# A change to a kernel

A Trainium2 kernel in raw Bass for eight cores. Each change is traced through the code before it is run; then its result is given, and at the end why.

## The inputs

From the reference program:

~~~python
kernel_name = 'mk_decoder_preln_d1_seqx_r8_2d7449'
~~~

The reference program's inputs, by name, type and shape, before any split over the cores:

~~~text
x: float32 [2, 256, 512]
ctx_4096: float32 [2, 512, 512]
L0_attn_norm_w: float32 [512]
L0_attn_in_proj_w: float32 [18560, 512]
L0_attn_conv_w: float32 [10240, 4]
L0_attn_conv_b: float32 [10240]
L0_attn_dt_bias: float32 [128]
L0_attn_A_log: float32 [128]
L0_attn_Dp: float32 [128]
L0_attn_gnorm_w: float32 [8192]
L0_attn_out_proj_w: float32 [512, 8192]
L0_xattn_x1_scale: float32 [1]
L0_xattn_x1_zp: float32 [1]
L0_xattn_x2_scale: float32 [1]
L0_xattn_x2_zp: float32 [1]
L0_ffn_W_up: float32 [512, 512]
L0_ffn_gate_w: float32 [4, 512]
L0_ffn_expert_bias: float32 [4]
L0_ffn_lora_A: float32 [4, 8, 512]
L0_ffn_lora_B: float32 [4, 512, 8]
~~~

## The kernel

This version passes the check below. Parts that the changes do not touch are left out, as marked.

~~~python
from contextlib import ExitStack
import numpy as np
import concourse.bass as bass
from concourse import mybir
P = 128
D_MODEL = 512
HALF = D_MODEL // 2
KT = D_MODEL // P
SEQS, SEQ = 2, 256
CORES = 8
OWN = SEQS * SEQ // CORES
WIN = SEQ
HIST = WIN - OWN
GROUPS = 8
LAST = GROUPS - 1
WARM_UP = 44
FIRST_WARM_UP = 46
SECOND_WARM_UP = 8
GCH = 1024
PAIRS = GCH // P
BLOCK = GCH // 2
HB = 8
HD = 64
DUO = 4 * HD
DUOS = PAIRS // 2
SLOTS = 1 + DUOS
TILES = 1 + PAIRS
WRING = 5
HRAW = 6
QRAW = 5
TAPS = 4
CONVS = 2 + PAIRS
EPS = 1e-5
EXPERTS, RANK = 4, 8
LORA = EXPERTS * RANK
NZ = LORA + EXPERTS
ROUND = float(2 ** 23)
MID = 128.0
MINUS = -1e30
ATANH = (0.33333208142790355, 0.2001076362138231, 0.1400090260932672, 0.14005993539252168)
# ... lines 41 to 43 left out
ACT = mybir.ActivationFunctionType
ALU = mybir.AluOpType
AX_X = mybir.AxisListType.X
def past(eng, s, count):
    if count > 0:
        eng.wait_ge(s, count)
class Steps:
    def __init__(self, sem, names):
        self.sem, self.names, self.made = sem, list(names), 0
    def did(self, ins, name):
        assert self.names[self.made] == name, (self.names[self.made], name)
        self.made += 1
        ins.then_inc(self.sem, 1)
    def until(self, name):
        return self.sem, self.names.index(name) + 1
def decoder_program(nc, x_win, dead_in, w_hid, w_bc, w_gate, w_dt, small_tab, d_tab, gn_tab, w_out, ctx_in, w_up, w_z, lora_b, acs_rows, out):
    with ExitStack() as stack:
        def sem(name):
            return stack.enter_context(nc.semaphore(name))
        top = [(nc.sbuf_base + 63) // 64 * 64]
        def put(name, shape, dt=F32, at=top):
            size = int(np.prod(shape[1:])) * (2 if dt == BF16 else 4)
            t = nc.alloc_sbuf_tensor_at(name, shape, dt, offset=at[0])
            at[0] += (size + 31) // 32 * 32
            return t
# ... lines 69 to 116 left out
        acc = put("acc", [OWN, D_MODEL], at=early)
        n_t = put("n_t", [OWN, D_MODEL], at=early)
        col = put("col", [OWN, D_MODEL], at=early)
# ... lines 120 to 148 left out
        lvl2 = put("lvl2", [P, KT, D_MODEL], BF16)
        wz = put("wz", [P, KT, NZ])
        lb = put("lb", [LORA + 1, D_MODEL])
        up_sum = put("up_sum", [P, D_MODEL])
        z_sum = put("z_sum", [P, NZ])
        ones_bf = put("ones_bf", [P, OWN], BF16)
        inv = put("inv", [P, 3])
        shift = put("shift", [P, 2])
        s12 = put("s12", [P, 4])
        unround = put("unround", [P, 1])
        lvl1_t = put("lvl1_t", [P, KT, OWN], BF16)
        rsum = put("rsum", [OWN, 1])
        stat2 = put("stat2", [OWN, 2, 6])
        mv2 = put("mv2", [OWN, 2, 2])
        var2 = put("var2", [OWN, 2])
        rstd2 = put("rstd2", [OWN, 2])
        aff = put("aff", [OWN, 3])
        n_tt = put("n_tt", [P, KT, OWN])
        logits = put("logits", [OWN, EXPERTS])
        lmax = put("lmax", [OWN, 1])
        hit = put("hit", [OWN, EXPERTS])
        turn = put("turn", [OWN, EXPERTS])
        zm = put("zm", [OWN, LORA + 1])
        zm_t = put("zm_t", [LORA + 1, OWN])
        acc_w = put("acc_w", [P, HALF])
        rstd_w = put("rstd_w", [P, 1])
        res = put("res", [P, HALF])
        assert top[0] <= nc.sbuf_usable_end, (top[0], nc.sbuf_usable_end)
        def bank(name):
            return stack.enter_context(nc.psum_tensor(name, [P, 512], F32))
        ps_p = [bank("ps_p0"), bank("ps_p1")]
        ps_t = [bank("ps_t0"), bank("ps_t1")]
        ps_g, ps_s, ps_d, ps_o = bank("ps_g"), bank("ps_s"), bank("ps_d"), bank("ps_o")
# ... lines 182 to 244 left out
        out_added = sem("out_added")
        scales = Steps(sem("scales"), ("turn0", "turn1", "turn2", "turn3", "unround", "ones",
                                       "inv0", "inv1", "ninv0", "shift0", "shift1", "s", "s_shift1", "s_shift2", "s_both"))
        ctx_scaled = sem("ctx_scaled")
        ctx_rounded = sem("ctx_rounded")
        lvl2_made = sem("lvl2_made")
        pe_tail = Steps(sem("pe_tail"), ("col", "joined", "w_sums", "up_sums", "lvl1_turned0", "lvl1_turned1", "row", "x", "acc_turned", "acc_spread",
                                         "z", "rstd_spread", "zm_turned", "ffn"))
        act_tail = Steps(sem("act_tail"), ("acc", "affine0", "affine1", "lvl1_kept0", "lvl1_kept1", "nt_kept", "acc_w",
                                           "up_sums"))
        pool_sums = Steps(sem("pool_sums"), ("up1", "z1", "up2", "z2", "up3", "z3"))
        pool_tail = Steps(sem("pool_tail"), ("rstd0", "acc_col", "rstd1"))
        vec_tail = Steps(sem("vec_tail"), (
            "col", "stats0", "aggr0", "var0", "naff", "aff0", "aff1", "lvl10", "lvl11", "wz", "rsum", "acc_row", "acc",
            "stats1", "aggr1", "var1", "nmean", "logits", "lmax", "hit", "first", "zm", "rstd_w", "zm_t", "res"))
        def has(g):
            return 0 <= g < GROUPS
        def slot(g, d):
            return SLOTS * g + 1 + d
        def slots(body, start=0):
            for g in range(start, GROUPS + 2):
                for i in range(SLOTS):
                    body(g, i, SLOTS * g + i)
        def tiles_of(k):
            g, i = divmod(k, SLOTS)
            if not has(g):
                return ()
            return (TILES * g,) if i == 0 else (TILES * g + 2 * i - 1, TILES * g + 2 * i)
        def raw_of(n):
            g, t = divmod(n, TILES)
            if t == 0:
                return bc_raw[:, g % 2, 0, :], bc_in[g % 2], 16 * (g // 2 + 1)
            m = DUOS * g + (t - 1) // 2
            return hid_raw[:, m % HRAW, (t - 1) % 2, :], hid_in[m % HRAW], 16 * (m // HRAW + 1)
        def turn_bank(g, at):
            return ps_t[at % 2]
        DUO3, BC, DUO0, DUO1, YT, DUO2 = range(6)
        block = stack.enter_context(nc.Block())
        @block.sync
        def _(sp):
            def load_bc(g):
                past(sp, proj_made, slot(g - 2, -1) + 1)
                sp.dma_start(bc_raw[:, g % 2], w_bc[g]).then_inc(bc_in[g % 2], 16)
            def load_hid(g, d):
                m = DUOS * g + d
                before, part = divmod(m - HRAW, DUOS)
                past(sp, w_lo_made, TILES * before + 1 + 2 * (part + 1))
                sp.dma_start(hid_raw[:, m % HRAW], w_hid[m]).then_inc(hid_in[m % HRAW], 16)
            def load_gate(g):
                first = KT * g + QRAW - KT
                gate_blocks(first, min(first + KT, KT * GROUPS))
            def gate_blocks(first, end):
                for n in range(first, end):
                    past(sp, gate_projected, n - QRAW + 1)
                    sp.dma_start(gate_raw[:, n % QRAW], w_gate[n]).then_inc(gate_in[n % QRAW], 16)
            def load_wo(g):
                first = 4 * g + QRAW - 4
                wo_blocks(first, min(first + 4, 4 * GROUPS))
            def wo_blocks(first, end):
                for n in range(first, end):
                    past(sp, out_made, n - QRAW + 1)
                    sp.dma_start(wo_raw[:, n % QRAW], w_out[n]).then_inc(wo_in[n % QRAW], 16)
            def load_rows(g):
                past(sp, diff_made, g - 1)
                for b in range(2):
                    src = acs_rows[2 * g + b:2 * g + b + 1].to_broadcast([OWN, HB, OWN])
                    sp.dma_start(rows[b * OWN:(b + 1) * OWN, g % 2], src).then_inc(rows_in[g % 2], 16)
# ... lines 312 to 340 left out
            for g in range(1, GROUPS + 1):
# ... lines 342 to 357 left out
                if g == 4:
                    for dst, src in ((wup[:], w_up), (wz[:], w_z), (lb[0:LORA], lora_b)):
                        sp.dma_start(dst, src).then_inc(ffn_in, 16)
            sp.wait_ge(*vec_tail.until("res"))
            sp.dma_start(out[:, 0:HALF], res[0:OWN]).then_inc(stored, 16)
            sp.wait_ge(stored, 32)
        @block.gpsimd
        def _(pool):
# ... lines 366 to 373 left out
            pool_pre.did(nc.gpsimd.memset(osum[:], 0.0), "zero_osum")
            pool.wait_ge(*pool_pre.until("zero_osum"))
            for ap, name in ((ident, "ident"), (ident_bf, "ident_bf")):
                pool_pre.did(nc.gpsimd.affine_select(out=ap[:], in_=ap[:], compare_op=ALU.not_equal, fill=1.0, base=0,
                                                     pattern=[[-1, P]], channel_multiplier=1), name)
            for n, base in enumerate((0, OWN, -OWN)):
                pool_pre.did(nc.gpsimd.affine_select(out=pair[:], in_=pair[:], compare_op=ALU.not_equal, fill=1.0,
                                                     base=base, pattern=[[-1, P]], channel_multiplier=1), f"pair{n}")
                pool.wait_ge(*pool_pre.until(f"pair{n}"))
            pool_pre.did(nc.gpsimd.affine_select(out=upper[:], in_=upper[:], compare_op=ALU.is_ge, fill=0.0, base=0,
                                                 pattern=[[1, P]], channel_multiplier=-1), "upper")
            pool.wait_ge(*pool_pre.until("upper"))
            for b in range(2):
                own = slice(b * OWN, (b + 1) * OWN)
                pool_pre.did(nc.gpsimd.tensor_copy(causal[own, :], upper[own, own]), f"causal{b}")
                pool.wait_ge(*pool_pre.until(f"causal{b}"))
            for b in range(2):
                pool.wait_ge(*vec_pre.until(f"ms{b}"))
                pool_pre.did(nc.gpsimd.tensor_tensor(rms[:, b:b + 1], ms_e[:, b:b + 1], half_f[:, 0:1], ALU.pow),
                             f"scale{b}")
            pool.wait_ge(*vec_pre.until("var"))
            pool_pre.did(nc.gpsimd.tensor_tensor(rstd_t[:], var_e[:], half_f[:, 0:1], ALU.pow), "rstd")
            def low_parts(k):
                for n in tiles_of(k):
                    pool.wait_ge(w_hi_made, n + 1)
                    nc.gpsimd.tensor_tensor(w_lo[:, n % WRING, :], raw_of(n)[0], w_hi[:, n % WRING, :].bitcast(F32),
                                            ALU.subtract).then_inc(w_lo_made, 1)
            def own_differences(g):
                if g:
                    pool.wait_ge(rows_in[g % 2], 32 * ((g + 1) // 2))
                    pool.wait_ge(cb_mixed, g)
                    nc.gpsimd.tensor_tensor(dec[:], rows[:, g % 2],
                                            acs_col[:, g, :].unsqueeze(2).to_broadcast([P, HB, OWN]), ALU.subtract
                                            ).then_inc(diff_made, 1)
                if g == 0:
                    pool.wait_ge(late_tabs_in, 16 * 3)
                past(pool, mix_made, g)
                nc.gpsimd.tensor_tensor(skip[:], pair[:, 0:OWN].unsqueeze(1).to_broadcast([P, HB, OWN]),
                                        d_all[:, g, :].unsqueeze(2).to_broadcast([P, HB, OWN]), ALU.mult
                                        ).then_inc(skip_made, 1)
            def steps_mixed(g):
                pool.wait_ge(cb_mixed, g + 1)
                nc.gpsimd.tensor_tensor(mix[:], mix[:], dt_col[:, g, :].unsqueeze(2).to_broadcast([P, HB, OWN]),
                                        ALU.mult).then_inc(dt_mixed, 1)
            def skip_mixed(g):
                pool.wait_ge(dt_mixed, g + 1)
                pool.wait_ge(skip_made, g + 1)
                nc.gpsimd.tensor_tensor(mix[:], mix[:], skip[:], ALU.add).then_inc(mix_made, 1)
            def group_norm(g):
                pool.wait_ge(ss_kept, g + 1)
                past(pool, out_added, g)
                nc.gpsimd.tensor_tensor(rstd_g[:], ss_g[:], half_f[:, 0:1], ALU.pow).then_inc(rstd_made, 1)
            def weight_sums(k):
                if k == 1:
                    pool.wait_ge(ffn_in, 48)
                else:
                    pool.wait_ge(*pool_sums.until(f"z{k - 1}"))
                for name, to, w in (("up", up_sum, wup), ("z", z_sum, wz)):
                    so_far = w[:, 0, :] if k == 1 else to[:]
                    pool_sums.did(nc.gpsimd.tensor_tensor(to[:], so_far, w[:, k, :], ALU.add), f"{name}{k}")
            def residual():
                pool.wait_ge(w_lo_made, 5)
                pool.wait_ge(*vec_pre.until("ln1"))
                pool_pre.did(nc.gpsimd.tensor_tensor(osum[OWN:P, :], xt[OWN:P, 1, :], ln[OWN:P, 1, :], ALU.add),
                             "residual")
                pool.wait_ge(*pool_pre.until("residual"))
            low_parts(0)
            low_parts(1)
            def step(g, i, k):
                if i == 0 and has(g - 1):
                    steps_mixed(g - 1)
                    skip_mixed(g - 1)
                low_parts(k + 2)
                if k == 0:
                    residual()
                if i == 0:
                    if has(g - 2):
                        group_norm(g - 2)
                if i == (2 if g else 3) and has(g):
                    own_differences(g)
                if g == LAST - 1 and i > 1:
                    weight_sums(i - 1)
            slots(step)
            pool.wait_ge(rstd_made, GROUPS)
            for n in range(2):
                pool.wait_ge(*vec_tail.until(f"var{n}"))
                pool_tail.did(nc.gpsimd.tensor_tensor(rstd2[:, n:n + 1], var2[:, n:n + 1], half_f[0:OWN, 0:1], ALU.pow),
                              f"rstd{n}")
                if n == 0:
                    pool.wait_ge(*vec_tail.until("col"))
                    pool.wait_ge(*act_tail.until("acc"))
                    pool_tail.did(nc.gpsimd.tensor_tensor(acc[:], acc[:], col[:], ALU.add), "acc_col")
        @block.scalar
        def _(act):
            act.dma_start(xt[:, 1], x_win[P:2 * P]).then_inc(x_in[1], 16)
            act.dma_start(small[:], small_tab).then_inc(small_in, 16)
            act.dma_start(dead_row[:], dead_in).then_inc(dead_row_in, 16)
            act.wait_ge(*pool_pre.until("half"))
            act_pre.did(nc.scalar.activation(warm[:], half_f[:], ACT.Exp), "warm")
            def high_part(n):
                raw, loaded, count = raw_of(n)
                act.wait_ge(loaded, count)
                if n >= WRING:
                    g, t = divmod(n - WRING, TILES)
                    act.wait_ge(proj_made, slot(g, -1 if t == 0 else (t - 1) // 2) + 1)
                nc.scalar.activation(w_hi[:, n % WRING, :], raw, ACT.Copy).then_inc(w_hi_made, 1)
            def high_parts(k):
                for n in tiles_of(k):
                    high_part(n)
# ... lines 483 to 507 left out
            def tanh_conv(i, k):
                act.wait_ge(conved, 6 * (k + 1))
                n = WIN + OWN if i == 0 else 2 * WIN
                nc.scalar.activation(ps_p[k % 2][:, 0:n], cacc[:, k % 2, 0:n], ACT.Tanh).then_inc(conv_tanh, 1)
            def keep_cb_old(g):
                act.wait_ge(cb_made, g + 1)
                past(act, yold_made, g)
                nc.scalar.copy(cb_old[:].rearrange("j t i -> j (t i)"), ps_t[BC % 2][:, 0:2 * OWN]
                               ).then_inc(cb_old_made, 1)
            def decay(g):
                act.wait_ge(diff_made, g + 1)
                nc.scalar.activation(dec[:], dec[:], ACT.Relu, scale=-1.0).then_inc(fall_made, 1)
                act.wait_ge(fall_made, g + 1)
                nc.scalar.activation(dec[:], dec[:], ACT.Exp, scale=-1.0).then_inc(decay_made, 1)
            def tanh_gate(g):
                act.wait_ge(gate_projected, KT * (g + 1))
                past(act, gate_made, g)
                nc.scalar.activation(thg[:], ps_g[:], ACT.Tanh, scale=0.5).then_inc(gate_tanh, 1)
            def squares(g):
                for j in range(2 if g == LAST else 1):
                    act.wait_ge(yg_made, g + 1 + j)
                    past(act, ss_summed, g)
                    c = slice(j * DUO, (j + 1) * DUO) if g == LAST else slice(0, BLOCK)
                    nc.scalar.activation(ysq[:, c], yg[:, c], ACT.Square, accum_out=ssq[:, j:j + 1]
                                         ).then_inc(ssq_made, 1)
            def context_scaled(k):
                if k == 0:
                    act.wait_ge(*scales.until("s_both"))
                    act.wait_ge(ctx_loaded, 16)
                nc.scalar.activation(ctx_raw[:, k], ctx_raw[:, k], ACT.Relu, scale=inv[:, 1:2], bias=cst[:, 3:4]
                                     ).then_inc(ctx_scaled, 1)
            def context_levels(k):
                act.wait_ge(ctx_rounded, k + 1)
                nc.scalar.activation(lvl2[:, k], ctx_raw[:, k], ACT.Identity, bias=unround[:, 0:1]
                                     ).then_inc(lvl2_made, 1)
# ... lines 543 to 559 left out
            def step_falls():
                act.wait_ge(*vec_pre.until("dt"))
                act.wait_ge(*act_pre.until("neg_a"))
                act_pre.did(nc.scalar.activation(ac_h[:], dt_h[:], ACT.Copy, scale=neg_a[:, 0:1]), "ac")
                act_pre.did(nc.scalar.activation(colsrc[:, 1], dt_h[:, HIST:WIN].unsqueeze(1).to_broadcast([P, 2, OWN]),
                                                 ACT.Copy), "dt_twice")
            def old_factors():
                act.wait_ge(*pe_pre.until("tables"))
                turned_f = [ps_s[:, j * P:(j + 1) * P].rearrange("t (g d h) -> t g d h", d=DUOS, h=4) for j in range(3)]
                act_pre.did(nc.scalar.copy(f_tab[:, :, :, 0, :], turned_f[0]), "tab_f0")
                for b in range(2):
                    duos = slice(2 * b, 2 * b + 2)
                    act_pre.did(nc.scalar.copy(f_tab[:, :, duos, 1, :], turned_f[1 + b][:, :, duos, :]), f"tab_f{b + 1}")
# ... lines 573 to 588 left out
            def step(g, i, k):
                if k == 0:
                    step_sizes()
                if has(g):
                    tap(g, i, k)
                if k == 0:
                    step_squares()
                    high_parts(2)
                if k:
                    high_parts(k + 2)
                if k == SLOTS - 1:
                    decay(0)
                if k == 2:
                    factors()
                if k == 3:
                    old_factors()
                    own_columns()
                if i == 2 and has(g):
                    keep_cb_old(g)
                if i == 3 and 2 <= g <= KT + 1:
                    context_scaled(g - 2)
                if i == 3 and has(g - 1):
                    squares(g - 1)
                if i == 4 and 2 <= g <= KT + 1:
                    context_levels(g - 2)
                if has(g):
                    tanh_conv(i, k)
                if i == 3 and 0 < g < LAST:
                    tanh_gate(g)
                if i == 3 and has(g) and g:
                    decay(g)
                if i == 3 and g == LAST:
                    tanh_gate(g)
                if k == SLOTS:
                    tanh_gate(0)
                if k == 1:
                    step_falls()
            slots(step)
            act.wait_ge(*vec_tail.until("stats0"))
            act_tail.did(nc.scalar.copy(acc[:], ps_p[0][0:OWN, :]), "acc")
            act.wait_ge(*vec_tail.until("aff1"))
            for j in range(2):
                c = slice(j * HALF, (j + 1) * HALF)
                act_tail.did(nc.scalar.activation(n_t[:, c], ps_p[0][0:OWN, c], ACT.Relu, scale=aff[:, 0:1],
                                                  bias=aff[:, 1:2]), f"affine{j}")
            for j in range(2):
                act.wait_ge(*pe_tail.until(f"lvl1_turned{j}"))
                act_tail.did(nc.scalar.activation(lvl1_t[:, 2 * j:2 * j + 2].rearrange("d k t -> d (k t)"),
                                                  ps_t[j][:, 0:2 * OWN], ACT.Identity, bias=unround[:, 0:1]),
                             f"lvl1_kept{j}")
            act.wait_ge(*pe_tail.until("acc_turned"))
            act_tail.did(nc.scalar.copy(n_tt[:].rearrange("d k t -> d (k t)"), ps_t[0][:, 0:KT * OWN]), "nt_kept")
            act.wait_ge(*pe_tail.until("acc_spread"))
            act_tail.did(nc.scalar.copy(acc_w[:], ps_p[1][:, 0:HALF]), "acc_w")
            act.wait_ge(*pe_tail.until("up_sums"))
            act_tail.did(nc.scalar.copy(lb[LORA:LORA + 1, :], ps_o[LORA:LORA + 1, :]), "up_sums")
            act.wait_ge(*vec_tail.until("res"))
            act.dma_start(out[:, HALF:D_MODEL], res[OWN:P]).then_inc(stored, 16)
        @block.tensor
        def _(pe):
            def three(dst, hi, lo, k, first, last):
                nc.tensor.matmul(dst, hi, h_hi[:, k, :], start=first, stop=False)
                nc.tensor.matmul(dst, lo, h_hi[:, k, :], start=False, stop=False)
                return nc.tensor.matmul(dst, hi, h_lo[:, k, :], start=False, stop=last)
            def keep_warm(bank, n):
                for _ in range(n):
                    nc.tensor.matmul(bank[:, 0:P], ident_bf[:], ident_bf[:], start=True, stop=True)
# ... lines 656 to 730 left out
            def turn_duo(g, d, at):
                k = slot(g, d)
                pe.wait_ge(silu_made, k + 1)
                if at == DUO3:
                    past(pe, yt_kept, g)
                    past(pe, hcf_made, DUOS * g + 1)
                elif at == DUO0:
                    past(pe, hcf_made, DUOS * g)
                elif at == DUO1:
                    pe.wait_ge(cb_old_made, g + 1)
                    pe.wait_ge(cb_made, g + 1)
                else:
                    pe.wait_ge(hcf_made, DUOS * g + 2)
                for c in range(2):
                    for t in range(2):
                        ins = nc.tensor.transpose(ps_t[at % 2][:, (2 * c + t) * P:(2 * c + t + 1) * P],
                                                  hid[:, k % 2, t, c * P:(c + 1) * P], ident[:])
                ins.then_inc(turned, 1)
            def from_old(g, duos=(0, 1)):
                pe.wait_ge(cb_old_made, g + 1)
                pe.wait_ge(hcf_made, DUOS * g + 2 + duos[-1] + 1)
                past(pe, yold_scaled, g + duos[0])
                if g == 0:
                    pe.wait_ge(*act_pre.until("tab_c5"))
                n = len(duos) * DUO
                at = slice(duos[0] * DUO, duos[0] * DUO + n)
                for t, rows in ((0, (slice(0, P),) * 2), (1, (slice(OWN, P), slice(0, OWN)))):
                    for b, part in enumerate(rows):
                        dst = ps_s[b * OWN:(b + 1) * OWN, at].rearrange("i (d c) -> i d c", c=DUO)
                        ins = nc.tensor.matmul(dst, cb_old[part, t, :],
                                               hcf[part, g % 2, 2 * b + duos[0]:2 * b + duos[-1] + 1, t, :],
                                               start=(t == 0), stop=(t == 1))
                ins.then_inc(yold_made, 1)
            def among_own(g, heads=range(HB)):
                pe.wait_ge(mix_made, g + 1)
                past(pe, ysum_made, g + heads[0] // 4)
                past(pe, ss_kept, g if g == LAST else g - 1)
                for h in heads:
                    for b in range(2):
                        own = slice(b * OWN, (b + 1) * OWN)
                        ins = nc.tensor.matmul(ps_d[own, h * HD:(h + 1) * HD], mix[own, h, :],
                                               hcf[own, g % 2, 2 * b + h // 4, 1, (h % 4) * HD:(h % 4 + 1) * HD],
                                               start=True, stop=True)
                ins.then_inc(ydiag_made, 1)
# ... lines 775 to 784 left out
            def turn_y(g):
                pe.wait_ge(yg_made, g + 1)
                pe.wait_ge(hcf_made, DUOS * (g + 1) + (1 if has(g + 1) else 0))
                for s in range(4):
                    ins = nc.tensor.transpose(ps_t[YT % 2][:, s * P:(s + 1) * P], yg[:, s * P:(s + 1) * P], ident[:])
                ins.then_inc(y_turned, 1)
            def turn_last_y(j):
                pe.wait_ge(yg_made, LAST + 1 + j)
                pe.wait_ge(hcf_made, DUOS * LAST + 3)
                past(pe, yt_kept, LAST + j)
                for s in (2 * j, 2 * j + 1):
                    ins = nc.tensor.transpose(ps_t[1][:, s * P:(s + 1) * P], yg[:, s * P:(s + 1) * P], ident[:])
                ins.then_inc(y_turned, 1)
# ... lines 798 to 805 left out
            def project_out(g, parts=range(4)):
                if g < LAST:
                    past(pe, out_added, g)
                else:
                    pe.wait_ge(gate_made, GROUPS)
                bank = ps_g if g == LAST else ps_o
                for s in parts:
                    n = 4 * g + s
                    pe.wait_ge(yt_kept, g + 1 + (s // 2 if g == LAST else 0))
                    pe.wait_ge(wo_in[n % QRAW], 16 * (n // QRAW + 1))
                    for b in range(2):
                        ins = nc.tensor.matmul(bank[b * OWN:(b + 1) * OWN, :], y_t[:, s, b, :],
                                               wo_raw[:, n % QRAW, b, :], start=(s == 0), stop=(s == 3))
                    ins.then_inc(out_made, 1)
            def column_sums():
                pe.wait_ge(lvl2_made, KT)
                past(pe, silu_made, SLOTS * GROUPS)
                for k in range(KT):
                    ins = nc.tensor.matmul(ps_p[1][0:OWN, :], ones_bf[:], lvl2[:, k, :], start=(k == 0),
                                           stop=(k == KT - 1))
                pe_tail.did(ins, "col")
            def sum_weights():
                pe.wait_ge(*pool_sums.until("z3"))
                pe_tail.did(nc.tensor.matmul(ps_d[:, P:P + NZ], one_row[:, 0:P], z_sum[:], start=True, stop=True),
                            "w_sums")
                pe_tail.did(nc.tensor.matmul(ps_o[0:OWN, :], one_row[:, 0:OWN], up_sum[:], start=True, stop=True),
                            "up_sums")
            def step(g, i, k):
                c = g - 1
                if k == 0:
                    project_steps()
                if has(g):
                    project(g, i, k)
                if i == 0:
                    if has(g - 2) and g - 2 < LAST - 1:
                        sum_squares(g - 2)
                        project_out(g - 2)
                    if c == 0:
                        project_gate(c, range(KT // 2, KT))
                    if has(c):
                        turn_duo(c, 3, DUO3)
                    if c == LAST:
                        turn_last_y(0)
                        from_old(LAST, (1,))
                        among_own(LAST, range(HB // 2, HB))
                        project_out(LAST, range(1))
                        turn_last_y(1)
                        project_out(LAST, range(1, 2))
                        project_out(LAST, range(2, 3))
                        sum_squares(LAST)
                        project_out(LAST, range(3, 4))
                        column_sums()
                if i == 1:
                    if has(c) and c < LAST:
                        from_old(c)
                        among_own(c)
                    if has(g) and g:
                        products_bc(g)
                if k == 1:
                    project_gate(g, range(1))
                if i == 2:
                    if g == 0:
                        project_gate(g, range(1, KT // 2))
                        products_bc(g)
                    elif has(g):
                        turn_duo(g, 0, DUO0)
                if i == 3:
                    if has(g) and g:
                        project_gate(g)
                    if g == 0:
                        turn_duo(g, 0, DUO0)
                        own_rows()
                        turn_tables()
                    if has(g):
                        turn_duo(g, 1, DUO1)
                    if has(c) and c < LAST:
                        turn_y(c)
                if i == 4:
                    if g == LAST:
                        sum_squares(c)
                        project_out(c, range(2))
                    if has(g):
                        turn_duo(g, 2, DUO2)
                    if g == LAST:
                        project_out(c, range(2, 4))
                        from_old(g, (0,))
                        among_own(g, range(HB // 2))
            slots(step)
            pe.wait_ge(out_added, GROUPS)
            pe_tail.did(nc.tensor.matmul(ps_p[0][0:OWN, :], pair[:, 0:OWN], osum[:], start=True, stop=True), "joined")
            sum_weights()
            for j in range(2):
                pe.wait_ge(*vec_tail.until(f"lvl1{j}"))
                for k in (2 * j, 2 * j + 1):
                    ins = nc.tensor.transpose(ps_t[j][:, (k % 2) * OWN:(k % 2 + 1) * OWN], n_t[:, k * P:(k + 1) * P],
                                              ident[0:OWN, 0:OWN])
                pe_tail.did(ins, f"lvl1_turned{j}")
            for j in range(2):
                pe.wait_ge(*act_tail.until(f"lvl1_kept{j}"))
                for k in (2 * j, 2 * j + 1):
                    row = nc.tensor.matmul(ps_s[0:OWN, 0:1], lvl1_t[:, k, :], ones_bf[:, 0:1], start=(k == 0),
                                           stop=(k == KT - 1))
                if j:
                    pe_tail.did(row, "row")
                for k in (2 * j, 2 * j + 1):
                    ins = nc.tensor.matmul(ps_g[0:OWN, :], lvl1_t[:, k, :], lvl2[:, k, :], start=(k == 0),
                                           stop=(k == KT - 1))
            pe_tail.did(ins, "x")
            halves = [(slice(b * OWN, (b + 1) * OWN), slice(b * HALF, (b + 1) * HALF)) for b in range(2)]
            pe.wait_ge(*vec_tail.until("acc"))
            for k in range(KT):
                ins = nc.tensor.transpose(ps_t[0][:, k * OWN:(k + 1) * OWN], acc[:, k * P:(k + 1) * P],
                                          ident[0:OWN, 0:OWN])
            pe_tail.did(ins, "acc_turned")
            for to, c in halves:
                ins = nc.tensor.matmul(ps_p[1][to, 0:HALF], ident[0:OWN, 0:OWN], acc[:, c], start=True, stop=True)
            pe_tail.did(ins, "acc_spread")
            pe.wait_ge(*act_tail.until("nt_kept"))
            for k in range(KT):
                ins = nc.tensor.matmul(ps_d[0:OWN, 0:NZ], n_tt[:, k, :], wz[:, k, :], start=(k == 0),
                                       stop=(k == KT - 1))
            pe_tail.did(ins, "z")
            for k in range(KT):
                if k == KT - 1:
                    pe.wait_ge(*pool_tail.until("rstd1"))
                    pe_tail.did(nc.tensor.matmul(ps_p[0][:, 0:1], pair[0:OWN, :], rstd2[:, 1:2], start=True, stop=True),
                                "rstd_spread")
                    pe.wait_ge(*vec_tail.until("zm"))
                    pe_tail.did(nc.tensor.transpose(ps_t[1][0:LORA + 1, 0:OWN], zm[:], ident[0:OWN, 0:OWN]),
                                "zm_turned")
                for to, c in halves:
                    nc.tensor.matmul(ps_s[to, 0:HALF], n_tt[:, k, :], wup[:, k, c], start=(k == 0), stop=False)
            pe.wait_ge(*vec_tail.until("zm_t"))
            pe.wait_ge(*act_tail.until("up_sums"))
            for to, c in halves:
                ins = nc.tensor.matmul(ps_s[to, 0:HALF], zm_t[:], lb[:, c], start=False, stop=True)
            pe_tail.did(ins, "ffn")
        @block.vector
        def _(dve):
            def after(steps, name):
                dve.wait_ge(*steps.until(name))
# ... lines 947 to 991 left out
            def conv(g, i, k):
                dve.wait_ge(tapped, k + 1)
                src = ps_p[k % 2]
                for j in range(1, TAPS):
                    for t in range(2):
# ... lines 997 to 1005 left out
                        nc.vector.scalar_tensor_tensor(
                            out=dst, in0=seen, scalar=conv_all[:, g, c, TAPS - 1 - j:TAPS - j], in1=dst,
                            op0=ALU.mult, op1=ALU.add).then_inc(conved, 1)
            def silu(k):
                g, i = divmod(k, SLOTS)
# ... lines 1011 to 1028 left out
                ins.then_inc(silu_made, 1)
            def keep_hid(g, d, at):
                dve.wait_ge(turned, slot(g, d) + 1)
                past(dve, ydiag_made, g - 1)
                nc.vector.tensor_tensor(
                    hcf[:, g % 2, d].rearrange("t c (h p) -> t (c h) p", h=4),
                    ps_t[at % 2][:].rearrange("t (s p) -> t s p", s=8),
                    f_tab[:, g, d].rearrange("t c h -> t (c h)").unsqueeze(2).to_broadcast([P, 8, HD]), ALU.mult
                ).then_inc(hcf_made, 1)
            def keep_cb(g):
                dve.wait_ge(turned, slot(g, -1) + 1)
                if g == 0:
                    after(pool_pre, "causal1")
                past(dve, cb_mixed, g)
                nc.vector.tensor_tensor(cb[:], ps_t[BC % 2][:, 2 * P:2 * P + OWN], causal[:], ALU.mult
                                        ).then_inc(cb_made, 1)
            def mix_cb(g):
                dve.wait_ge(decay_made, g + 1)
                dve.wait_ge(cb_made, g + 1)
                past(dve, ydiag_made, g)
                nc.vector.tensor_tensor(mix[:], dec[:], cb[:].unsqueeze(1).to_broadcast([P, HB, OWN]), ALU.mult
                                        ).then_inc(cb_mixed, 1)
            def outputs(g):
# ... lines 1052 to 1059 left out
                dve.wait_ge(yold_scaled, g + 1)
                nc.vector.tensor_tensor(y_sum[:], ps_d[:], y_old[:], ALU.add).then_inc(ysum_made, 1)
                dve.wait_ge(ysum_made, g + 1)
                dve.wait_ge(gate_made, g + 1)
                past(dve, y_turned, g)
                past(dve, ssq_made, g)
                nc.vector.tensor_tensor(yg[:], y_sum[:], gate[:], ALU.mult).then_inc(yg_made, 1)
            def last_old(j):
                dve.wait_ge(yold_made, LAST + 1 + j)
                c, h = slice(j * DUO, (j + 1) * DUO), slice(4 * j, 4 * j + 4)
                nc.vector.tensor_tensor(y_old[:, c].rearrange("i (h p) -> i h p", h=4),
                                        ps_s[:, c].rearrange("i (h p) -> i h p", h=4),
                                        eacs_col[:, LAST, h].unsqueeze(2).to_broadcast([P, 4, HD]), ALU.mult
                                        ).then_inc(yold_scaled, 1)
            def last_sum(j):
                c = slice(j * DUO, (j + 1) * DUO)
                dve.wait_ge(ydiag_made, LAST + 1 + j)
                dve.wait_ge(yold_scaled, LAST + 1 + j)
                nc.vector.tensor_tensor(y_sum[:, c], ps_d[:, c], y_old[:, c], ALU.add).then_inc(ysum_made, 1)
                dve.wait_ge(ysum_made, LAST + 1 + j)
                dve.wait_ge(gate_made, LAST + 1)
                dve.wait_ge(y_turned, LAST)
                dve.wait_ge(ssq_made, LAST)
                nc.vector.tensor_tensor(yg[:, c], y_sum[:, c], gate[:, c], ALU.mult).then_inc(yg_made, 1)
            def keep_last_y(j):
                dve.wait_ge(y_turned, LAST + 1 + j)
                dve.wait_ge(out_made, 4 * LAST)
                nc.vector.tensor_tensor(
                    y_t[:, 2 * j:2 * j + 2].rearrange("c s b i -> c (s b) i"),
                    ps_t[1][:, j * DUO:(j + 1) * DUO].rearrange("c (s i) -> c s i", s=4),
                    gn_all[:, LAST, 4 * j:4 * j + 4].unsqueeze(2).to_broadcast([P, 4, OWN]), ALU.mult
                ).then_inc(yt_kept, 1)
# ... lines 1092 to 1099 left out
            def silu_gate(g):
                dve.wait_ge(gate_tanh, g + 1)
                past(dve, yg_made, g)
                nc.vector.scalar_tensor_tensor(out=gate[:], in0=thg[:], scalar=1.0, in1=ps_g[:], op0=ALU.add,
                                               op1=ALU.mult).then_inc(gate_made, 1)
            def keep_squares(g):
                dve.wait_ge(ss_summed, g + 1)
                past(dve, rstd_made, g)
                nc.vector.tensor_scalar(ss_g[:], ps_d[:, 0:1], 1.0 / GCH, 4 * EPS, ALU.mult, ALU.add
                                        ).then_inc(ss_kept, 1)
            def add_out(g):
                dve.wait_ge(out_made, 4 * (g + 1))
                dve.wait_ge(rstd_made, g + 1)
                if g:
                    dve.wait_ge(out_added, g)
                else:
                    after(pool_pre, "residual")
                nc.vector.scalar_tensor_tensor(out=osum[:], in0=(ps_g if g == LAST else ps_o)[:],
                                               scalar=rstd_g[:, 0:1], in1=osum[:],
                                               op0=ALU.mult, op1=ALU.add).then_inc(out_added, 1)
            def softplus_start():
                after(act_pre, "ex")
                vec_pre.did(nc.vector.tensor_scalar_add(poly[:], ex, 2.0), "ex2")
                after(vec_pre, "ex2")
                vec_pre.did(nc.vector.reciprocal(recip[:], poly[:]), "recip")
                after(vec_pre, "recip")
                vec_pre.did(nc.vector.tensor_tensor(z, ex, recip[:], ALU.mult), "z")
# ... lines 1127 to 1136 left out
            def softplus_dt():
                after(vec_pre, "log1p")
                after(act_pre, "dtx")
                vec_pre.did(nc.vector.scalar_tensor_tensor(out=dt_h[:], in0=poly[:], scalar=2.0, in1=dtx,
                                                           op0=ALU.mult, op1=ALU.add), "dt")
            def softplus_sums():
                after(act_pre, "ac")
                for t, name in ((slice(0, HIST), "acs_old"), (slice(HIST, WIN), "acs_own")):
                    vec_pre.did(nc.vector.tensor_tensor_scan(acs_h[:, t], one_row[:, 0:t.stop - t.start], ac_h[:, t],
                                                             0.0, ALU.mult, ALU.add), name)
            def first_differences():
                after(pe_pre, "rows")
                after(act_pre, "tab_c1")
                nc.vector.tensor_tensor(dec[:], ps_o[:].rearrange("j (h i) -> j h i", h=HB),
                                        acs_col[:, 0, :].unsqueeze(2).to_broadcast([P, HB, OWN]), ALU.subtract
                                        ).then_inc(diff_made, 1)
            def factors():
                after(act_pre, "fex")
                vec_pre.did(nc.vector.tensor_tensor(fsrc[:, 0:P], fex[:, 0:P], dt_h[:, 0:P], ALU.mult), "f0")
                after(pool_pre, "ones_f1")
                vec_pre.did(nc.vector.tensor_tensor(fsrc[:, P + OWN:P + 2 * OWN], fex[:, P:HIST], dt_h[:, P:HIST],
                                                    ALU.mult), "f1")
            def context_rounded(k):
                dve.wait_ge(ctx_scaled, k + 1)
                nc.vector.tensor_scalar(ctx_raw[:, k], ctx_raw[:, k], 255.0, ROUND, ALU.min, ALU.add
                                        ).then_inc(ctx_rounded, 1)
            def tail(ins, name):
                vec_tail.did(ins, name)
            def column_part():
                after(pe_tail, "col")
                tail(nc.vector.tensor_scalar(col[:], ps_p[1][0:OWN, :], s12[0:OWN, 1:2], s12[0:OWN, 3:4], ALU.mult,
                                             ALU.add), "col")
            def step(g, i, k):
                c = g - 1
                if k == 3:
                    factors()
                if k >= 2 and has((k - 1) // SLOTS):
                    silu(k - 1)
                if k == 0:
                    softplus_start()
                if k == SLOTS - 1:
# ... lines 1178 to 1199 left out
                if k == 1:
                    softplus_dt()
                if i == 0:
                    if has(g - 2) and g - 2 < LAST - 1:
                        keep_squares(g - 2)
                    if has(c) and c < LAST:
                        keep_hid(c, 3, DUO3)
                    if c == LAST:
                        last_old(0)
                        last_sum(0)
                        keep_hid(c, 3, DUO3)
                        keep_last_y(0)
                        last_old(1)
                        last_sum(1)
                        keep_last_y(1)
                        add_out(LAST - 1)
                        keep_squares(LAST)
                        add_out(LAST)
                    if c == 0:
                        silu_gate(c)
                if i == 1:
                    if has(g) and g:
# ... lines 1222 to 1238 left out
                if i == 4:
                    if has(g):
                        keep_hid(g, 2, DUO2)
                    if 0 < g < LAST:
                        mix_cb(g)
            slots(step)
            def statistics(n, src):
                tail(nc.vector.bn_stats(stat2[:, n, :], src), f"stats{n}")
                after(vec_tail, f"stats{n}")
                tail(nc.vector.bn_aggr(mv2[:, n, :], stat2[:, n, :]), f"aggr{n}")
                after(vec_tail, f"aggr{n}")
                tail(nc.vector.tensor_scalar_add(var2[:, n:n + 1], mv2[:, n, 1:2], EPS), f"var{n}")
                if n:
                    tail(nc.vector.tensor_scalar_mul(zm[:, LORA:LORA + 1], mv2[:, n, 0:1], -1.0), "nmean")
                after(pool_tail, f"rstd{n}")
            column_part()
            after(pe_tail, "joined")
            statistics(0, ps_p[0][0:OWN, :])
            tail(nc.vector.tensor_tensor(aff[:, 2:3], rstd2[:, 0:1], inv[0:OWN, 2:3], ALU.mult), "naff")
            tail(nc.vector.tensor_tensor(aff[:, 0:1], rstd2[:, 0:1], inv[0:OWN, 0:1], ALU.mult), "aff0")
            after(vec_tail, "naff")
            tail(nc.vector.scalar_tensor_tensor(out=aff[:, 1:2], in0=mv2[:, 0, 0:1], scalar=aff[:, 2:3],
                                                in1=cst[0:OWN, 1:2], op0=ALU.mult, op1=ALU.add), "aff1")
            for j, c in enumerate((slice(0, HALF), slice(HALF, D_MODEL))):
                after(act_tail, f"affine{j}")
                tail(nc.vector.tensor_scalar(n_t[:, c], n_t[:, c], ROUND, ROUND + 255.0, ALU.add, ALU.min), f"lvl1{j}")
            after(pe_tail, "w_sums")
            tail(nc.vector.scalar_tensor_tensor(out=wz[:], in0=ps_d[:, P:P + NZ].unsqueeze(1).to_broadcast([P, KT, NZ]),
                                                scalar=-1.0 / D_MODEL, in1=wz[:], op0=ALU.mult, op1=ALU.add), "wz")
            after(pe_tail, "row")
            tail(nc.vector.tensor_scalar(rsum[:], ps_s[0:OWN, 0:1], s12[0:OWN, 2:3], None, ALU.mult), "rsum")
            after(vec_tail, "rsum")
            after(pool_tail, "acc_col")
            tail(nc.vector.tensor_scalar(acc[:], acc[:], rsum[:, 0:1], None, ALU.add), "acc_row")
            after(pe_tail, "x")
            after(vec_tail, "acc_row")
            tail(nc.vector.scalar_tensor_tensor(out=acc[:], in0=ps_g[0:OWN, :], scalar=s12[0:OWN, 0:1], in1=acc[:],
                                                op0=ALU.mult, op1=ALU.add), "acc")
            after(vec_tail, "acc")
            statistics(1, acc[:])
            after(pe_tail, "z")
            tail(nc.vector.scalar_tensor_tensor(out=logits[:], in0=ps_d[0:OWN, LORA:NZ], scalar=rstd2[:, 1:2],
                                                in1=cst[0:OWN, 4:8], op0=ALU.mult, op1=ALU.add), "logits")
            after(vec_tail, "logits")
            tail(nc.vector.tensor_reduce(lmax[:], logits[:], AX_X, ALU.max), "lmax")
            after(vec_tail, "lmax")
            tail(nc.vector.scalar_tensor_tensor(out=hit[:], in0=logits[:], scalar=lmax[:, 0:1], in1=turn[:],
                                                op0=ALU.is_equal, op1=ALU.mult), "hit")
            after(vec_tail, "hit")
            tail(nc.vector.tensor_reduce(lmax[:], hit[:], AX_X, ALU.max), "first")
# ... lines 1289 to 1295 left out
            tail(nc.vector.tensor_copy(rstd_w[:], ps_p[0][:, 0:1]), "rstd_w")
            after(pe_tail, "zm_turned")
            tail(nc.vector.tensor_copy(zm_t[:], ps_t[1][0:LORA + 1, 0:OWN]), "zm_t")
# ... lines 1299 to 1303 left out
def kernel(**inputs):
# ... lines 1305 to 1309 left out
    def stationary(rows):
        n = rows.shape[0] // P
        return rows.reshape(n, P, KT, P).transpose(0, 3, 2, 1).reshape(n, P, D_MODEL)
# ... lines 1313 to 1340 left out
    for core in range(CORES):
        seq, part = divmod(core, SEQ // OWN)
        before = HIST - part * OWN
# ... lines 1344 to 1353 left out
    for name in order:
        value = own_inputs[0].get(name, shared.get(name))
        args.append(nc.dram_tensor("in_" + name, value.shape, F32, kind="ExternalInput").ap())
    acs_rows = nc.dram_tensor("acs_rows", (2 * GROUPS, HB, OWN), F32, kind="Internal").ap()
    out = nc.dram_tensor("out", (OWN, D_MODEL), F32, kind="ExternalOutput").ap()
# ... lines 1359 to 1363 left out
~~~

## The check

Each version is built for the chip and then run in the instruction-level simulator with its race detector on. The run must end, and the outputs must be finite and agree with the reference within bounds. A version can fail by a data race, a semaphore race, a deadlock, NaN or inf, wrong values, a read of memory that it has not written, or a refusal by the build. The simulator fills memory that was never written with NaN and refuses most reads of bytes that still belong to an earlier tile. The race detector takes semaphore waits and drains, with what follows from them, as order. Queue order serves between TensorE's matmuls and transposes, except in the row-tile case below; on another engine it does not order a compute instruction's write after an earlier compute instruction's read, whatever the distance. It also counts as data races, when nothing orders them, two engines on one PSUM bank and 32-partition quadrant, reads included; two matmuls from different row tiles of one tiling mode into one bank and quadrant; and two Pool instructions in which different Q7 cores both read or both write the same 16 partitions, the cores being counted from each operand's start partition. A wait on an engine's compute instruction covers its earlier compute instructions. Most reads of SBUF or PSUM bytes last written under another tensor's name are refused, padding included.

## Change 1, to the kernel above

~~~diff
--- before.py
+++ after.py
@@ -16,6 +16,7 @@
 WARM_UP = 44
 FIRST_WARM_UP = 46
 SECOND_WARM_UP = 8
+TAIL_WARM_UP = 28
 GCH = 1024
 PAIRS = GCH // P
 BLOCK = GCH // 2
@@ -157,7 +158,7 @@
         s12 = put("s12", [P, 4])
         unround = put("unround", [P, 1])
         lvl1_t = put("lvl1_t", [P, KT, OWN], BF16)
-        rsum = put("rsum", [OWN, 1])
+        rsum = put("rsum", [P, 1])
         stat2 = put("stat2", [OWN, 2, 6])
         mv2 = put("mv2", [OWN, 2, 2])
         var2 = put("var2", [OWN, 2])
@@ -253,10 +254,10 @@
         act_tail = Steps(sem("act_tail"), ("acc", "affine0", "affine1", "lvl1_kept0", "lvl1_kept1", "nt_kept", "acc_w",
                                            "up_sums"))
         pool_sums = Steps(sem("pool_sums"), ("up1", "z1", "up2", "z2", "up3", "z3"))
-        pool_tail = Steps(sem("pool_tail"), ("rstd0", "acc_col", "rstd1"))
+        pool_tail = Steps(sem("pool_tail"), ("rstd0", "rstd1"))
         vec_tail = Steps(sem("vec_tail"), (
-            "col", "stats0", "aggr0", "var0", "naff", "aff0", "aff1", "lvl10", "lvl11", "wz", "rsum", "acc_row", "acc",
-            "stats1", "aggr1", "var1", "nmean", "logits", "lmax", "hit", "first", "zm", "rstd_w", "zm_t", "res"))
+            "col", "stats0", "aggr0", "var0", "naff", "aff0", "aff1", "lvl10", "lvl11", "wz", "acc_col", "acc",
+            "stats1", "aggr1", "var1", "nmean", "rsum", "logits", "lmax", "hit", "first", "zm", "rstd_w", "zm_t", "res"))
         def has(g):
             return 0 <= g < GROUPS
         def slot(g, d):
@@ -459,10 +460,6 @@
                 pool.wait_ge(*vec_tail.until(f"var{n}"))
                 pool_tail.did(nc.gpsimd.tensor_tensor(rstd2[:, n:n + 1], var2[:, n:n + 1], half_f[0:OWN, 0:1], ALU.pow),
                               f"rstd{n}")
-                if n == 0:
-                    pool.wait_ge(*vec_tail.until("col"))
-                    pool.wait_ge(*act_tail.until("acc"))
-                    pool_tail.did(nc.gpsimd.tensor_tensor(acc[:], acc[:], col[:], ALU.add), "acc_col")
         @block.scalar
         def _(act):
             act.dma_start(xt[:, 1], x_win[P:2 * P]).then_inc(x_in[1], 16)
@@ -639,7 +636,8 @@
             act.wait_ge(*pe_tail.until("acc_turned"))
             act_tail.did(nc.scalar.copy(n_tt[:].rearrange("d k t -> d (k t)"), ps_t[0][:, 0:KT * OWN]), "nt_kept")
             act.wait_ge(*pe_tail.until("acc_spread"))
-            act_tail.did(nc.scalar.copy(acc_w[:], ps_p[1][:, 0:HALF]), "acc_w")
+            act.wait_ge(*vec_tail.until("rsum"))
+            act_tail.did(nc.scalar.activation(acc_w[:], ps_p[1][:, 0:HALF], ACT.Identity, bias=rsum[:, 0:1]), "acc_w")
             act.wait_ge(*pe_tail.until("up_sums"))
             act_tail.did(nc.scalar.copy(lb[LORA:LORA + 1, :], ps_o[LORA:LORA + 1, :]), "up_sums")
             act.wait_ge(*vec_tail.until("res"))
@@ -845,9 +843,10 @@
                     if has(c):
                         turn_duo(c, 3, DUO3)
                     if c == LAST:
-                        turn_last_y(0)
+                        among_own(LAST, range(HB // 2))
                         from_old(LAST, (1,))
                         among_own(LAST, range(HB // 2, HB))
+                        turn_last_y(0)
                         project_out(LAST, range(1))
                         turn_last_y(1)
                         project_out(LAST, range(1, 2))
@@ -889,11 +888,11 @@
                     if g == LAST:
                         project_out(c, range(2, 4))
                         from_old(g, (0,))
-                        among_own(g, range(HB // 2))
             slots(step)
             pe.wait_ge(out_added, GROUPS)
             pe_tail.did(nc.tensor.matmul(ps_p[0][0:OWN, :], pair[:, 0:OWN], osum[:], start=True, stop=True), "joined")
             sum_weights()
+            keep_warm(ps_t[1], TAIL_WARM_UP)
             for j in range(2):
                 pe.wait_ge(*vec_tail.until(f"lvl1{j}"))
                 for k in (2 * j, 2 * j + 1):
@@ -903,8 +902,9 @@
             for j in range(2):
                 pe.wait_ge(*act_tail.until(f"lvl1_kept{j}"))
                 for k in (2 * j, 2 * j + 1):
-                    row = nc.tensor.matmul(ps_s[0:OWN, 0:1], lvl1_t[:, k, :], ones_bf[:, 0:1], start=(k == 0),
-                                           stop=(k == KT - 1))
+                    for b in range(2):
+                        row = nc.tensor.matmul(ps_p[0][b * OWN:(b + 1) * OWN, 0:1], lvl1_t[:, k, :], ones_bf[:, 0:1],
+                                               start=(k == 0), stop=(k == KT - 1))
                 if j:
                     pe_tail.did(row, "row")
                 for k in (2 * j, 2 * j + 1):
@@ -928,6 +928,7 @@
             for k in range(KT):
                 if k == KT - 1:
                     pe.wait_ge(*pool_tail.until("rstd1"))
+                    pe.wait_ge(*vec_tail.until("rsum"))
                     pe_tail.did(nc.tensor.matmul(ps_p[0][:, 0:1], pair[0:OWN, :], rstd2[:, 1:2], start=True, stop=True),
                                 "rstd_spread")
                     pe.wait_ge(*vec_tail.until("zm"))
@@ -1164,8 +1165,7 @@
                 vec_tail.did(ins, name)
             def column_part():
                 after(pe_tail, "col")
-                tail(nc.vector.tensor_scalar(col[:], ps_p[1][0:OWN, :], s12[0:OWN, 1:2], s12[0:OWN, 3:4], ALU.mult,
-                                             ALU.add), "col")
+                tail(nc.vector.tensor_scalar(col[:], ps_p[1][0:OWN, :], s12[0:OWN, 1:2], None, ALU.mult), "col")
             def step(g, i, k):
                 c = g - 1
                 if k == 3:
@@ -1206,10 +1206,10 @@
                         keep_hid(c, 3, DUO3)
                     if c == LAST:
                         last_old(0)
+                        keep_hid(c, 3, DUO3)
                         last_sum(0)
-                        keep_hid(c, 3, DUO3)
+                        last_old(1)
                         keep_last_y(0)
-                        last_old(1)
                         last_sum(1)
                         keep_last_y(1)
                         add_out(LAST - 1)
@@ -1250,6 +1250,9 @@
                 tail(nc.vector.tensor_scalar_add(var2[:, n:n + 1], mv2[:, n, 1:2], EPS), f"var{n}")
                 if n:
                     tail(nc.vector.tensor_scalar_mul(zm[:, LORA:LORA + 1], mv2[:, n, 0:1], -1.0), "nmean")
+                    after(pe_tail, "row")
+                    tail(nc.vector.tensor_scalar(rsum[:], ps_p[0][:, 0:1], s12[:, 2:3], s12[:, 3:4], ALU.mult, ALU.add),
+                         "rsum")
                 after(pool_tail, f"rstd{n}")
             column_part()
             after(pe_tail, "joined")
@@ -1265,13 +1268,11 @@
             after(pe_tail, "w_sums")
             tail(nc.vector.scalar_tensor_tensor(out=wz[:], in0=ps_d[:, P:P + NZ].unsqueeze(1).to_broadcast([P, KT, NZ]),
                                                 scalar=-1.0 / D_MODEL, in1=wz[:], op0=ALU.mult, op1=ALU.add), "wz")
-            after(pe_tail, "row")
-            tail(nc.vector.tensor_scalar(rsum[:], ps_s[0:OWN, 0:1], s12[0:OWN, 2:3], None, ALU.mult), "rsum")
-            after(vec_tail, "rsum")
-            after(pool_tail, "acc_col")
-            tail(nc.vector.tensor_scalar(acc[:], acc[:], rsum[:, 0:1], None, ALU.add), "acc_row")
+            after(vec_tail, "col")
+            after(act_tail, "acc")
+            tail(nc.vector.tensor_tensor(acc[:], acc[:], col[:], ALU.add), "acc_col")
             after(pe_tail, "x")
-            after(vec_tail, "acc_row")
+            after(vec_tail, "acc_col")
             tail(nc.vector.scalar_tensor_tensor(out=acc[:], in0=ps_g[0:OWN, :], scalar=s12[0:OWN, 0:1], in1=acc[:],
                                                 op0=ALU.mult, op1=ALU.add), "acc")
             after(vec_tail, "acc")
~~~

### Trace

1. Hunks in order.
- `TAIL_WARM_UP = 28`: a constant.
- `rsum` goes from [OWN, 1] to [P, 1].
- Step names: `acc_col` moves from pool_tail to vec_tail, `acc_row` goes, `rsum` moves after `nmean`.
- Pool tail: the `acc_col` add and its two waits go.
- ACT: `acc_w` becomes an Identity activation with `bias=rsum[:, 0:1]`, plus a wait on `rsum`.
- PE: `among_own(LAST, range(HB // 2))` moves from g=7, i=4 to g=8, i=0; `turn_last_y(0)` goes behind the second half.
- PE tail: `keep_warm(ps_t[1], 28)`; `row` goes into both halves of ps_p[0] column 0 instead of ps_s; `rstd_spread` also waits on `rsum`.
- DVE: `col` loses its added constant; `keep_hid` and `last_old(1)` move earlier; `rsum` is computed inside `statistics(1)`; `acc_col` is now a DVE add.

2. Do the new names match the `did` order? DVE tail emits col, stats0, aggr0, var0, naff, aff0, aff1, lvl10, lvl11, wz, acc_col, acc, stats1, aggr1, var1, nmean, rsum, logits. That is the new tuple. Pool emits rstd0, rstd1, also the tuple. Names on left-out tail lines (1289 to 1295, 1299 to 1303) cannot be checked.

3. Does the reordered last group deadlock? PE at g=8, i=0: `turn_duo(7,3)` (silu_made 40, yt_kept 7, hcf_made 29), then among_own heads 0-3 (mix_made 8, ysum_made 7, ss_kept 7) giving ydiag 8, then from_old(1) (hcf_made 28+2+1+1=32, yold_scaled 8) giving yold 9, then heads 4-7 (ysum_made 8) giving ydiag 9, then turn_last_y(0) (yg_made 8, hcf 31, yt_kept 7).
DVE: silu(39) comes first in that step; last_old(0) needs yold 8 from from_old(7,(0,)) at g=7, i=4; keep_hid needs turned for slot (7,3), made before any of the above; hcf becomes 32; last_sum(0) needs ydiag 8, then makes ysum 8 and yg 8; last_old(1) needs yold 9; keep_last_y(0) needs y_turned 8; last_sum(1) needs ydiag 9; keep_last_y(1) needs y_turned 9.
PE's turn_last_y(1) needs yg 9 and yt_kept 8, both made by DVE instructions that wait only for earlier PE work. The chain advances. `keep_squares(6)`, which supplies ss_kept 7, sits on left-out lines; the PE wait on it has only moved later, and DVE's first dependence on that half is last_sum(0).

4. Can among_own heads 0-3 lack their hcf data now? Their operands are hcf 0 and 2 of parity 1; `from_old(g, (0,))` earlier on PE waited for hcf_made 31. Heads 4-7 use 1 and 3, behind the wait for 32.

5. ps_d: does the second half write while last_sum(0) reads the bank? `past(pe, ysum_made, g + heads[0] // 4)` asks for 8, the increment of that read. Sum_squares(LAST) follows turn_last_y(1), which waited for yg 9, after last_sum(1)'s read. For ps_s, from_old(1) waits yold_scaled 8, so last_old(0) is done; last_old(1) reads after yold 9, and the next PE write is ffn, behind `out_added` 8. Both banks are separated.

6. ps_t[1]: turn_last_y(0) overwrites DUO2's transposes. hcf_made 31 covers keep_hid(7,2). turn_last_y(1) waits yt_kept 8. No reader overlaps.

7. DVE overwrites: y_old and y_sum were read by outputs(6). PE waited yg_made 7 in turn_y(6) at g=7, i=3, before from_old(7,(0,)), whose yold 8 last_old(0) awaits; so those reads are ordered by semaphores. yg's old readers are covered by y_turned 7 and ssq_made 7. hcf parity 1 slot 3 was read by among_own(5), covered by ydiag 6.

8. Row tiles: among_own's b=0 uses rows 0-63 into partitions 0-63 and b=1 rows 64-127 into 64-127, so different quadrants; its new neighbours write ps_t[0] and ps_s. No row-tile pair meets in one bank and quadrant.

9. keep_warm on ps_t[1]: is the old reader finished? That is keep_last_y(1), earlier on DVE than add_out(LAST), and PE has waited `out_added, GROUPS`. The later lvl1_turned1 transposes follow in PE order and overwrite the columns read. ident_bf is written by `affine_select`; its placement and PE's first wait for it are left out. Columns 0:128 of a [P, 512] bank fit.

10. Row into ps_p[0]: prior readers are stats0 on DVE and acc, affine0, affine1 on ACT. PE waits `lvl1_kept0`, later on ACT than affine1, and ACT's acc waited stats0. Accumulation: the Trainium skill's PSUM page says a starting matmul clears bits over the bank and the quadrants it writes. b=0 owns quadrants 0-1, b=1 owns 2-3, and each starts at k=0; nothing else writes ps_p[0] between k=0 and k=3, as x goes to ps_g. The sums stay whole.

11. Rsum reads ps_p[0] after `row`, the last matmul of the set, which covers earlier PE work. The next write, rstd_spread, waits for `rsum`. Does rsum wait for something later on PE? No: `row` precedes x, and DVE already passed x. rstd1 comes from Pool after var1, so no cycle. ACT's acc_w waits acc_spread and rsum; rsum waits for no ACT step after lvl1_kept1.

12. acc_col on DVE: `after(vec_tail, "col")` and `after(act_tail, "acc")` replace Pool's waits; acc (the x add) waits acc_col. Both inputs start at partition 0. Rsum's two pointer scalars are fp32 columns of s12 [P, 4]; rsum's reading of partitions 64-127 of s12 is new, and its writer, quant_scales, is left out, although the tensor is declared at P rows beside inv and unround, which are used at all P. The activation bias is [P, 1], a legal form.

13. Values: acc now lacks the per-token constant c = s12[2]*row + s12[3]. Variance is unchanged. wz had its column mean removed (`scalar=-1.0 / D_MODEL`), so z is unchanged. The up product adds c*sum(wup) less, and nmean uses the mean without c, multiplied by up_sum in lb's last row: it cancels. The residual needs c back: acc_w partition b*64+i is token i, half b, and rsum holds the same token's value in both halves. The constant formerly in col's second scalar is included once. Exactly equivalent apart from rounding.

14. Weighing: no fault found. The riskiest new access is the row sum in ps_p[0], closed by `act_tail` lvl1_kept0 before it and `pe.wait_ge(*vec_tail.until("rsum"))` before the overwrite. The remainder of doubt is s12's upper partitions and ident_bf's placement, on left-out lines. The forecast is a pass.

Verdict before the run: it passes the check (chance of passing: 86 in 100).

### Result

The version passed the check. It also gave the right result on a Trainium2 chip.

## Why change 1 passed

A near version failed with a data race:

~~~text
PsumBankConflict: PSUM bank conflict (core 0): DVE READ(ps_s) and the earlier PE WRITE(ps_s) both use PSUM bank 5, partitions 0-31, and nothing orders them: the earlier instruction is PE instruction #1544 and engine DVE is only synchronized with PE instructions through #1529.
Prior Instruction I-3305 :  PE Matmult out=[dt.float32@ps_s_set:[[512, 64], [1, 256]]] in=[dt.float32@wup_91_set+1024:[[2048, 128], [1, 256]], dt.float32@n_tt_140_set+128:[[256, 128], [1, 64]]] start_tensor_calc=False stop_tensor_calc=False tile_size=(128, 64) tile_position=(0, 0) 
[cut]
~~~

From that version to this one:

~~~diff
--- before.py
+++ after.py
@@ -904,5 +904,5 @@
                 for k in (2 * j, 2 * j + 1):
                     for b in range(2):
-                        row = nc.tensor.matmul(ps_s[b * OWN:(b + 1) * OWN, 0:1], lvl1_t[:, k, :], ones_bf[:, 0:1],
+                        row = nc.tensor.matmul(ps_p[0][b * OWN:(b + 1) * OWN, 0:1], lvl1_t[:, k, :], ones_bf[:, 0:1],
                                                start=(k == 0), stop=(k == KT - 1))
                 if j:
@@ -929,4 +929,5 @@
                 if k == KT - 1:
                     pe.wait_ge(*pool_tail.until("rstd1"))
+                    pe.wait_ge(*vec_tail.until("rsum"))
                     pe_tail.did(nc.tensor.matmul(ps_p[0][:, 0:1], pair[0:OWN, :], rstd2[:, 1:2], start=True, stop=True),
                                 "rstd_spread")
@@ -1251,5 +1252,5 @@
                     tail(nc.vector.tensor_scalar_mul(zm[:, LORA:LORA + 1], mv2[:, n, 0:1], -1.0), "nmean")
                     after(pe_tail, "row")
-                    tail(nc.vector.tensor_scalar(rsum[:], ps_s[:, 0:1], s12[:, 2:3], s12[:, 3:4], ALU.mult, ALU.add),
+                    tail(nc.vector.tensor_scalar(rsum[:], ps_p[0][:, 0:1], s12[:, 2:3], s12[:, 3:4], ALU.mult, ALU.add),
                          "rsum")
                 after(pool_tail, f"rstd{n}")
~~~

The riskiest choice is where the token row sums wait for their late reader. `rsum` is now computed inside `statistics(1)`, after `acc`, while PE has already been released by `acc` to go on. The near version kept the sums in `ps_s`, which PE soon reuses for the `wup` products. DVE's `after(pe_tail, "row")` orders the read after the sums, but nothing held the products of k=0 to k=2 back until the read was done; those of k=3 stand behind PE's wait for `zm`, which DVE makes after `rsum`.

The message names the product at k=2, first half (`wup_91_set+1024`, `n_tt_140_set+128`), as PE instruction #1544, with DVE synchronized only through #1529. Counting 4 `acc_turned` transposes, 2 `acc_spread`, 4 `z` and then 5 `wup` products gives 15, so #1529 is likely the last `x` matmul.

This version puts the sums in `ps_p[0]`. Its earlier readers finish before `lvl1_kept0`, and its next PE writer is `rstd_spread`, now behind `pe.wait_ge(*vec_tail.until("rsum"))`. The old kernel read `ps_s` too, but before `acc`, for which PE waited. The deciding rule, that two engines on one bank and quadrant need an order, comes from the check and the message; the Trainium skill's PSUM page says that such accesses at the same time raise a hardware error.

The trace in hindsight. Steps 10 and 11 decided it: they name the earlier readers of `ps_p[0]` and the `rsum` wait before `rstd_spread`. One statement is false. Step 5 says of `ps_s` "the next PE write is ffn"; the next write is the `wup` product at k=0, and `ffn` comes after all eight of those. Its conclusion holds, since both stand behind `out_added`, but the products of k=0 to k=2 are the writes that nothing ordered against the read in the near version, and the message names one of them. Step 3 is loose in two places: `turned` for slot (7,3) is made after `from_old(7,(0,))` on PE, and `last_sum(1)`, which makes yg 9, also waits for `gate_made` and for ACT's `ssq_made` 7; neither closes a cycle. The pass settles for this version the doubts about the upper partitions of `s12`, the placement of `ident_bf` and the step names on left-out lines. Step 3 rests partly on left-out lines for `keep_squares(6)`.

To carry over. When a PSUM result's read is moved later on another engine, list every following TensorE write to that bank and quadrant, and check that each waits for the read's own step or a later one, not for an older one.
